# A change to a kernel

A Trainium2 kernel in raw Bass. Each change is traced through the code before it is run; then its result is given, and at the end why.

## The inputs

From the reference program:

~~~python
kernel_name = 'mk_decoder_preln_d2_seqx_r8_9543f6'
~~~

The reference program's inputs, by name, type and shape:

~~~text
x: float32 [8, 128, 256]
ctx_2048: float32 [8, 128, 256]
itok_BxS_0_1023: int32 [8, 128]
L0_attn_w_query: float32 [256, 2048]
L0_attn_wkv_a: float32 [256, 128]
L0_attn_wkv_b: float32 [64, 3072]
L0_attn_kv_norm_w: float32 [64]
L0_attn_out_proj_w: float32 [2048, 256]
L0_xattn_W_kvc: float32 [256, 64]
L0_xattn_W_dq: float32 [256, 96]
L0_xattn_W_uq: float32 [96, 2048]
L0_xattn_W_qr: float32 [96, 1024]
L0_xattn_W_uk: float32 [64, 2048]
L0_xattn_W_kr: float32 [64, 64]
L0_xattn_W_uv: float32 [64, 2048]
L0_xattn_W_o: float32 [2048, 256]
L0_ffn_gate_w: float32 [32, 256]
L0_ffn_gate_b: float32 [32]
L0_ffn_w_gate: float32 [32, 256, 128]
L0_ffn_b_gate: float32 [32, 128]
L0_ffn_w_up: float32 [32, 256, 128]
L0_ffn_b_up: float32 [32, 128]
L0_ffn_w_down: float32 [32, 128, 256]
L0_ffn_b_down: float32 [32, 256]
L1_attn_norm_w: float32 [256]
L1_attn_in_proj_w: float32 [1024, 256]
L1_attn_conv_w: float32 [512, 1, 4]
L1_attn_conv_b: float32 [512]
L1_attn_x_proj_w: float32 [33, 512]
L1_attn_dt_w: float32 [512, 1]
L1_attn_dt_b: float32 [512]
L1_attn_A_log: float32 [512, 16]
L1_attn_D_param: float32 [512]
L1_attn_out_proj_w: float32 [256, 512]
L1_xattn_w: float32 [256]
L1_xattn_u: float32 [256]
L1_ffn_w1: float32 [1024, 256]
L1_ffn_w2: float32 [256, 1024]
~~~

## The kernel

This version passes the check below. Parts that the changes do not touch are left out, as marked.

~~~python
import concourse.bass as bass
from concourse import mybir
from contextlib import ExitStack
fp32 = mybir.dt.float32
bf16 = mybir.dt.bfloat16
i32 = mybir.dt.int32
u32 = mybir.dt.uint32
ALU = mybir.AluOpType
ACT = mybir.ActivationFunctionType
AX = mybir.AxisListType
P = 128
NB = 8
D = 256
DC = D // P
T = NB * P
H = 16
R = 64
GH = 4
NG = H // GH
QC = 96
# ... lines 21 to 23 left out
I = 128
# ... lines 25 to 27 left out
CT = DI // P
ST = 16
KCONV = 4
PAD = KCONV - 1
INNER = 1024
IC = INNER // P
NEG = -1.0e30
MAGIC = 12582912.0
LN_EPS = 1e-5
class Chain:
    def __init__(self, eng, sem):
        self.eng, self.sem, self.base, self.n = eng, sem, 0, 0
    def mark(self, ins):
        ins.then_inc(self.sem, 1)
        self.n += 1
    def wait(self):
        self.eng.wait_ge(self.sem, self.base + self.n)
    def link(self, ins):
        self.mark(ins)
        self.wait()
    def enter(self, i, per):
        self.before, self.per = self.n, per
        self.base, self.n = self.n + i * per, 0
    def leave(self, rounds):
        assert self.n == self.per, (self.n, self.per)
        self.base, self.n = 0, self.before + rounds * self.per
def decoder(nc, a, out):
    ctx = ExitStack()
    with ctx:
        def sem(name):
            return nc.alloc_semaphore(name=name)
        WORDS = 53200
        arena = ctx.enter_context(nc.sbuf_tensor("arena", [P, WORDS], fp32))
        ps = ctx.enter_context(nc.psum_tensor("ps", [P, 8, 512], fp32))
# ... lines 62 to 64 left out
        psb = ps[:, :, :].bitcast(bf16)
        def view(at, n, pat=None, dt=fp32, parts=P, **dims):
            assert at + n <= WORDS, (at, n)
            v = arena[0:parts, at:at + n]
            if dt is not fp32:
                v = v.bitcast(dt)
            return v.rearrange(pat, **dims) if pat else v
# ... lines 72 to 75 left out
        at = 6144
# ... lines 77 to 86 left out
        ident_b = view(at, 64, dt=bf16); at += 64
        stats = view(at, NB * 6, "p (b k) -> p b k", b=NB); at += NB * 6
        mv = view(at, NB * 2, "p (b k) -> p b k", b=NB); at += NB * 2
        var_eps = view(at, NB); at += NB
        scales = view(at, 2 * NB, "p (e b) -> p e b", e=2); at += 2 * NB
        rstd, both = scales[:, 0], scales[:, 1]
        mean_rstd = view(at, NB); at += NB
        roots = view(at, 2 * NB, "p (e b) -> p e b", e=2); at += 2 * NB
        neg_half = view(at, 1); at += 1
        kv_norm = view(at, 1); at += 1
        assert at <= 9216
        W0 = 9216
# ... lines 99 to 103 left out
        for name, base, kc, cw in (("A", A0, P, DC), ("X", X0, QC, 1)):
            o = base
            L = {"kc": kc, "chunks": cw}
# ... lines 107 to 137 left out
        class Norm:
            def __init__(self, tag, parts=((0, NB),), banks=(0, 1)):
                self.parts, self.banks = parts, banks
                self.stats_in = sem(tag + "_stats_in")
                self.var_ready = sem(tag + "_var_ready")
                self.rstd_ready = sem(tag + "_rstd_ready")
                self.h_ready = sem(tag + "_h_ready")
# ... lines 145 to 148 left out
            def dve_variance(self, eng, k=0):
                eng.wait_ge(self.stats_in, self.parts[k][1])
                for b in range(*self.parts[k]):
                    eng.bn_aggr(mv[:, b, :], stats[:, b, :]).then_inc(self.var_ready, 1)
            def dve_begin(self, eng, k):
                for b in range(*self.parts[k]):
                    self.dve_stats(eng, b)
                self.dve_variance(eng, k)
            def dve_end(self, eng, k):
                eng.wait_ge(self.rstd_ready, 2 * k + 2)
                eng.wait_ge(self.var_ready, self.parts[k][1])
                for b in range(*self.parts[k]):
                    eng.tensor_scalar(h[:, b, :], x[:, b, :], mv[:, b, 0:1], rstd[:, b:b + 1], ALU.subtract,
                                      ALU.mult).then_inc(self.h_ready, 1)
            def dve(self, eng, begun=False):
                if not begun:
                    for b in range(NB):
                        self.dve_stats(eng, b)
# ... lines 167 to 186 stand in the diff
                    if b % 2 == 0 and b >= 4:
                        eng.wait_ge(self.hT_ready, b // 2 - 1)
                    for c in range(DC):
                        at = (b % 2) * D + c * P
                        t = eng.transpose(ps[:, self.banks[(b // 2) % 2], at:at + P], h[:, b, c * P:(c + 1) * P], ident)
                    if b % 2:
                        t.then_inc(self.hT_done, 1)
            def act(self, eng, scale=None, pairs=(0, NB // 2), into=None):
                for k in range(*pairs):
                    eng.wait_ge(self.hT_done, k + 1)
                    src = ps[:, self.banks[k % 2], :].rearrange("p (b c t) -> p c b t", b=2, c=DC)
                    dst = hT[:, :, k * D:(k + 1) * D].rearrange("p c (b t) -> p c b t", b=2)
                    if into:
                        for c in range(DC):
                            t = eng.activation(into[c][:, 2 * k:2 * k + 2, 1:], src[:, c], ACT.Copy)
                        t.then_inc(self.hT_ready, 1)
                    elif scale is None:
                        eng.activation(dst, src, ACT.Copy).then_inc(self.hT_ready, 1)
                    else:
                        for c in range(DC):
                            t = eng.activation(dst[:, c], src[:, c], ACT.Copy, scale=scale[:, c:c + 1])
                        t.then_inc(self.hT_ready, 1)
        class Keys:
            def __init__(self, tag, banks):
                self.banks = banks
                self.raw = sem(tag + "_key_raw")
                self.parts = sem(tag + "_key_parts")
                self.turned = sem(tag + "_key_turned")
# ... lines 215 to 265 left out
        def act_key_root(eng, K, half):
            eng.wait_ge(K.ssq, half + 1)
            eng.activation(keytmp[0:R, half, :], ps[0:R, half, :], ACT.Sqrt, bias=rms_eps[0:R, :],
                           scale=1.0 / R).then_inc(K.root, 1)
        def act_key_place(eng, L, K, half, latent=False):
# ... lines 271 to 284 left out
        def loaded(eng, *names):
            for n in names:
                eng.wait_ge(loads[n][0], loads[n][1])
# ... lines 288 to 294 left out
        VO_BANK = (5, 6, 0, 1)
        voX_done, voX_out = sem("voX_done"), sem("voX_out")
        normA = Norm("nA")
        LA, LX = layer["A"], layer["X"]
        ABSX_BANK = (6, 2)
# ... lines 300 to 308 left out
        with nc.Block() as block:
            @block.sync
            def _(eng):
# ... lines 312 to 339 left out
            def _(eng):
# ... lines 341 to 362 left out
            def _(eng):
# ... lines 364 to 391 left out
                for n in (1, 3):
                    dst, src = vo_pair("A", n, VO_BANK[n])
# ... lines 394 to 396 left out
            def _(eng):
                for half in range(2):
                    act_key_latent(eng, LX, keysX, half)
                def absorbed(c):
                    eng.wait_ge(absA_done, c + 1)
                    dst = LA["wq"][:, c].rearrange("p (q e) m -> p q (e m)", e=2)
# ... lines 403 to 483 left out
        SLOTS_A = len(order)
# ... lines 485 to 526 left out
        stats_in, var_ready, eps_ready, rstd_ready = sem("stats_in"), sem("var_ready"), sem("eps_ready"), sem("rstd_ready")
        h_ready, hT_done, hT_ready = sem("h_ready"), sem("hT_done"), sem("hT_ready")
        small_done, small_ready = sem("latents_or_logits_done"), sem("latents_or_logits")
        top_ready, topi_ready, tokens_out = sem("top_ready"), sem("topi_ready"), sem("tokens_out")
        BANK_O = {"A": 7, "X": 6}
        SCALE = {"A": float(P) ** -0.5, "X": float(VH + R) ** -0.5}
        with nc.Block() as block:
            @block.sync
            def _(eng):
                eng.wait_ge(voX_done, 4)
                for e in range(0, E, 8):
                    for c in range(DC):
                        load(eng, "wgu", wgu[:, c, e:e + 8], a["E_gu"][:, c, e:e + 8])
                down_sent = False
                for b in range(NB):
                    if not down_sent and last_of["X", b] > last_of["A", NB - 1]:
                        eng.wait_ge(o_done, last_of["A", NB - 1] + 1)
                        load(eng, "wdn", wdn, a["E_dn"])
                        load(eng, "bias", bias_gu, a["E_bias"])
                        load(eng, "bias_dn", bias_dn, a["E_bias_dn"])
                        down_sent = True
                    eng.wait_ge(h_ready, end_no["X", b] + 1)
                    eng.dma_start(hd[b * P:(b + 1) * P], h[:, b]).then_inc(tokens_out, 16)
            @block.tensor
            def _(eng):
                def queries(i):
                    name, b, g = slots[i]
                    L = layer[name]
# ... lines 555 to 850 left out
            def _(eng):
                eng.iota(iotaJ, pattern=[[1, NBLK]], base=0, channel_multiplier=0,
                         allow_small_or_imprecise_dtypes=True).then_inc(s_iota, 1)
                eng.iota(iotaT, pattern=[[0, 1]], base=0, channel_multiplier=1,
                         allow_small_or_imprecise_dtypes=True).then_inc(s_iota, 1)
                eng.iota(iotaP, pattern=[[1, P]], base=0, channel_multiplier=0,
                         allow_small_or_imprecise_dtypes=True).then_inc(s_iota, 1)
                eng.wait_ge(tokens_out, 16 * NB)
# ... lines 859 to 901 left out
            def _(eng):
                eng.wait_ge(neg_top, 1)
                eng.activation(gw, gw, ACT.Exp).then_inc(w_exp, 1)
                eng.wait_ge(s_iota, 2)
                for k in range(2):
                    ns = slice(HM * k, HM * (k + 1))
                    eng.wait_ge(blk_ready, k + 1)
                    eng.activation(id_blk[:, 0, ns], at_blk[:, ns], ACT.Copy, scale=iotaT).then_inc(id_ready, 1)
                    for b in range(NB // 2 * k, NB // 2 * (k + 1)):
                        ns = slice(b * TOPK, (b + 1) * TOPK)
                        eng.activation(id_blk[:, 1, ns], at_blk[:, ns], ACT.Copy, scale=float(b)).then_inc(id_ready, 1)
            @block.tensor
            def _(eng):
                for n in range(NB * TOPK):
                    if n % HM == 0:
                        eng.wait_ge(id_ready, (NB // 2 + 1) * (n // HM + 1))
                    if n % 8 == 0:
                        eng.wait_ge(at_ready, n + 8)
                    t = eng.matmul(ps[:, 6, 0:2 * NBLK], at_pos[:, n], id_blk[:, :, n],
                                   start=n == 0, stop=n == NB * TOPK - 1)
                t.then_inc(map_done, 1)
                eng.wait_ge(owner_ready, 1)
                eng.matmul(ps[0:1, 7, 0:NBLK], owner, ident[:, 0:NBLK], start=True, stop=True).then_inc(map_done, 1)
# ... lines 925 to 939 left out
        w_out = view(44420, 1024, "p (k m) -> p k m", k=CT)
# ... lines 941 to 951 left out
        with nc.Block() as block:
            @block.gpsimd
            def _(eng):
                for s in range(RUNS):
                    u = s % 4
                    if s >= 4:
                        eng.wait_ge(xT_done, s - 3)
                    eng.indirect_dma_start(xin[:, u], None, hd,
                                           bass.IndirectOffsetOnAxis(ap=tok_i[:, s:s + 1].bitcast(u32), axis=0)
                                           ).then_inc(x_in[u], 16)
            @block.sync
            def _(eng):
                eng.wait_ge(spread_step, 2)
                load(eng, "w1", w1, a["F_w1"])
                load(eng, "w2", w2, a["F_w2"])
                load(eng, "vecs", vecs, a["M_vec"])
                load(eng, "w_in", w_in, a["M_in"])
                load(eng, "w_bc", w_bc, a["M_bc"])
                load(eng, "w_out", w_out, a["M_out"])
                for s in range(RUNS):
                    u = s % 4
                    eng.wait_ge(y_ready, s + 1)
                    eng.dma_start(ys[s * P:(s + 1) * P, :], yout[:, u]).then_inc(y_out[u], 16)
                for u in range(4):
                    eng.wait_ge(y_out[u], 16 * ((RUNS + 3 - u) // 4))
            @block.tensor
            def _(eng):
                def turn(s):
                    d, u = s % 2, s % 4
                    eng.wait_ge(x_in[u], 16 * (s // 4) + 16)
                    if s >= 2:
                        eng.wait_ge(xT_ready, s - 1)
                    for c in range(DC):
                        t = eng.transpose(ps[:, d, c * P:(c + 1) * P], xin[:, u, c * P:(c + 1) * P], ident)
                    t.then_inc(xT_done, 1)
# ... lines 987 to 999 left out
                def down(s):
                    d = s % 2
                    e = eng.snap(e_down, min_val=0, max_val=E - 1)
                    eng.wait_ge(act_ready, s + 1)
                    if s >= 2:
                        eng.wait_ge(y_ready, s - 1)
                    eng.matmul(ps[:, 6 + d, 0:D], act_[:, d], wdn[:, bass.ds(e, 1), :].rearrange("p a m -> p (a m)"),
                               start=True, stop=True).then_inc(dn_done, 1)
# ... lines 1008 to 1029 left out
            def _(eng):
# ... lines 1031 to 1075 left out
            def _(eng):
# ... lines 1077 to 1126 left out
        w1q = view(o, 1024, "p (k m) -> p k m", dt=bf16, k=DC); o += 1024
        w2q = view(o, 1024, "p (k m) -> p k m", dt=bf16, k=IC); o += 1024
        wab, wcl, wsc = view(o, 2), view(o + 2, 2), view(o + 4, 2)
# ... lines 1130 to 1133 left out
        HALVES = ((0, NB // 2), (NB // 2, NB))
# ... lines 1135 to 1139 left out
        def scales_in(eng, ch, k):
            some = slice(*HALVES[k])
# ... lines 1142 to 1146 left out
        def scales_root(eng, k):
            some = slice(*HALVES[k])
            eng.wait_ge(roots_in, k + 1)
            eng.activation(roots[:, :, some], roots[:, :, some], ACT.Sqrt).then_inc(roots_ready, 1)
        def scales_out(eng, ch, k):
            some = slice(*HALVES[k])
# ... lines 1153 to 1167 left out
        HB = NB // 2
# ... lines 1169 to 1173 left out
        yg = view(o, 4096, "p (c t) -> p c t", c=CT); o += 4096
# ... lines 1175 to 1205 left out
        SLOTS = CT * ST
# ... lines 1207 to 1210 left out
        Csb = [view(33792, 1024), view(34816, 1024), yg[:, 2], yg[:, 3]]
# ... lines 1212 to 1214 left out
        dBuT_done, dA_ready, h_ready = sem("scan_dBuT"), sem("scan_dA"), sem("scan_h")
        hC_ready, hC_last, y_done = sem("scan_hC"), sem("scan_hC_last"), sem("scan_y")
        dA_zero, y_gated = sem("scan_dA_zero"), sem("scan_gated")
# ... lines 1218 to 1222 left out
        def direct(s):
            return state(s) % ST in DIRECT
        def direct_before(s):
# ... lines 1226 to 1234 stand in the diff
            @block.sync
            def _(eng):
                for k in range(2):
                    eng.wait_ge(bcf_ready, k + 1)
                    eng.dma_start(half(c_rows, k), half(bcf[2 * E + ST:3 * E], k)).then_inc(c_stored, 16)
                eng.wait_ge(c_stored, 32)
                eng.wait_ge(z_done, 2 * CT)
                for i in range(2 * ST):
                    if i >= 4:
                        eng.wait_ge(hC_ready, 2 * (i - 4) + 2)
                    n = i % ST
                    eng.dma_start(Csb[i % 4], c_rows[n:n + 1, :].to_broadcast([P, T])).then_inc(c_in[i % 4], 16)
            @block.tensor
            def _(eng):
                def project(m, bank, k):
                    for c in range(DC):
                        t = eng.matmul(ps[:, bank, :], w_in[:, c, m * P:(m + 1) * P], half(hT[:, c], k),
# ... lines 1252 to 1258 left out
                def bc_dt(k):
                    for n, c in enumerate(XC_ORDER[k]):
# ... lines 1261 to 1305 left out
                def turn_dtu(c):
# ... lines 1307 to 1313 left out
                    for b in range(NB):
                        at = (b % 4) * P
                        t = eng.transpose(ps[:, r + b // 4, at:at + P], dtu[:, c, b * P:(b + 1) * P], ident)
                    t.then_inc(dtuT_done, 1)
                def dBu_in(s):
# ... lines 1319 to 1328 left out
                    for b in range(NB):
                        at = (b % 4) * P
                        t = eng.transpose(psD[d][:, b // 4, at:at + P], sT[:, j % 2, b, k * P:(k + 1) * P], ident)
                    t.then_inc(dBuT_done, 1)
                def skip_term(s):
                    c, k = channels(s), s % 2
                    if c >= 2:
                        eng.wait_ge(y_gated, k + 1)
# ... lines 1337 to 1340 left out
                def y_sum(s):
# ... lines 1342 to 1344 left out
                    if s == SLOTS - 1:
# ... lines 1346 to 1355 left out
                for s in range(SLOTS + 2):
                    if s == 0:
                        eng.wait_ge(btok_ready, 1)
                    if s + 1 < SLOTS:
                        dBu_in(s + 1)
                    if s == 0:
                        turn_dtu(0)
                        turn_dtu(1)
                    if s == 2:
# ... lines 1365 to 1378 stand in the diff
                eng.activation(sel[0:3 * E], id3[0:3 * E].unsqueeze(2).to_broadcast([3 * E, E, P]), ACT.Copy).then_inc(sel_ready, 1)
                for k, w in enumerate((w1, w2)):
                    loaded(eng, f"w{k + 1}")
                    eng.activation(magnitude[:, k], w.rearrange("p k m -> p (k m)"), ACT.Abs,
                                   accum_out=wab[:, k:k + 1]).then_inc(wab_ready, 1)
                loaded(eng, "vecs")
                w0 = KCONV * (CT - 1)
                for j in range(KCONV):
                    eng.activation(diagW[:, j], ident, ACT.Copy, scale=cw[:, w0 + j:w0 + j + 1]).then_inc(diag_in, 1)
                for c in range(CT):
                    eng.activation(diagD[:, c], ident, ACT.Copy, scale=Dp[:, c:c + 1]).then_inc(diag_in, 1)
                def xi(n, k):
                    m = n
                    eng.wait_ge(xi_done, CT * k + n + 1)
                    if m < CT - 1:
                        last = KCONV * m + KCONV - 1
                        eng.activation(half(xc[:, m], k), ps[:, XI_BANK[k][m], :], ACT.Identity, bias=cb[:, m:m + 1],
                                       scale=cw[:, last:last + 1])
                    eng.activation(padded[m][:, k * HB:(k + 1) * HB, PAD:], ps[:, XI_BANK[k][m], :].rearrange(tq, b=HB),
                                   ACT.Copy).then_inc(xi_ready, 1)
# ... lines 1399 to 1407 left out
                def bc_rows(k):
                    eng.wait_ge(proj_done, k + 1)
                    eng.activation(half(bcf[0:3 * E + 1], k), ps[0:3 * E + 1, PROJ_BANK[k], :],
                                   ACT.Copy).then_inc(bcf_ready, 1)
                def magnitudes(k):
                    eng.wait_ge(dt_done, k + 1)
                    for c in range(CT):
                        eng.activation(half(dtu[:, c], k), ps[:, k, :], ACT.Abs, bias=dtb[:, c:c + 1],
                                       scale=dtw[:, c:c + 1]).then_inc(abs_ready, 1)
# ... lines 1417 to 1497 left out
            def _(eng):
# ... lines 1499 to 1511 left out
                def conv(c, k):
                    acc = half(xc[:, c], k).rearrange(tq, b=HB)
                    src = padded[c][:, k * HB:(k + 1) * HB]
# ... lines 1515 to 1617 left out
            def _(eng):
# ... lines 1619 to 1628 left out
                some = slice(*HALVES[1])
# ... lines 1630 to 1652 left out
                for s in range(SLOTS - 1):
                    i = state(s)
                    eng.wait_ge(h_ready, s + 1)
# ... lines 1656 to 1659 left out
        o = W0
# ... lines 1661 to 1663 left out
        names = ("wp", "op", "sv", "sn", "zv", "zn", "ev", "tmp", "qp", "pp", "den", "num")
        W = {}
        for k, n in enumerate(names):
            W[n] = []
            for c in range(DC):
                if o + T + 8 > W0 + 16384 and o < W0 + 20480:
                    o = W0 + 20480
                W[n].append(view(o, T + 8)); o += T + 8
        assert o <= 51104, o
        op_done, op_ready = sem("out_proj_done"), sem("out_proj_added")
        normW = Norm("nW", parts=HALVES)
        normF = Norm("nF", parts=HALVES)
# ... lines 1676 to 1681 left out
        yw_ready, yT_done, xw_ready = sem("wkv_y"), sem("wkv_T_done"), sem("wkv_added")
        BIG = 1.0e38
        tb = "p (b t) -> p b t"
# ... lines 1685 to 1701 stand in the diff
                    for c in range(DC):
                        at = (b % 4) * P
                        t = eng.transpose(ps[:, K_BANK[c] + b // 4, at:at + P], h[:, b, c * P:(c + 1) * P], ident)
                    t.then_inc(kT_done, 1)
                for b in range(NB):
                    if b == 0:
                        eng.wait_ge(yw_ready, DC)
                    if b >= 4:
                        eng.wait_ge(xw_ready, b - 3)
# ... lines 1711 to 1716 stand in the diff
                for c in range(DC):
                    eng.tensor_copy(W["wp"][c][:, 0:T], wkv_w[:, c:c + 1].to_broadcast([P, T])).then_inc(edges, 1)
                for c in range(DC):
# ... lines 1720 to 1727 left out
                loaded(eng, "vT")
                for c in range(DC):
                    eng.wait_ge(e2_ready, c + 1)
# ... lines 1731 to 1737 stand in the diff
                    w = {n: W[n][c][:, 0:T] for n in names}
                    r = 4 * c
                    eng.wait_ge(s_ready, c + 1)
                    eng.wait_ge(edges, 5 * DC)
                    eng.activation(w["sn"], w["sv"], ACT.Relu, scale=-1.0).then_inc(relu_step, 1)
                    eng.wait_ge(relu_step, r + 1)
                    eng.activation(w["sv"], w["sv"], ACT.Relu).then_inc(relu_step, 1)
                    eng.activation(two_banks(A2_BANK[c]), w["sn"], ACT.Exp, scale=-1.0).then_inc(a2_ready, 1)
                    eng.wait_ge(relu_step, r + 2)
                    eng.activation(w["sv"], w["sv"], ACT.Exp, scale=-1.0).then_inc(e2_ready, 1)
                    eng.wait_ge(z_ready2, c + 1)
                    eng.activation(w["zn"], w["zv"], ACT.Relu, scale=-1.0).then_inc(relu_step, 1)
                    eng.wait_ge(relu_step, r + 3)
                    eng.activation(w["zv"], w["zv"], ACT.Relu).then_inc(relu_step, 1)
                    eng.activation(w["zn"], w["zn"], ACT.Exp, scale=-1.0).then_inc(e1_ready, 1)
# ... lines 1753 to 1755 left out
                    eng.activation(two_banks(A1_BANK[c]), w["zv"], ACT.Exp, scale=-1.0).then_inc(a1_ready, 1)
                for c in range(DC):
                    w = {n: W[n][c][:, 0:T] for n in names}
                    eng.wait_ge(den_ready, c + 1)
# ... lines 1760 to 1772 stand in the diff
                    if b == NB // 2:
                        normW.dve_variance(eng, 0)
                normW.dve_variance(eng, 1)
# ... lines 1776 to 1790 left out
                for c in range(DC):
# ... lines 1792 to 1795 left out
                    ch.mark(eng.tensor_tensor_scan(W["qp"][c][:, 1:T + 1], a2, w["sv"], 0.0, ALU.mult, ALU.add))
# ... lines 1797 to 1804 left out
                    eng.tensor_tensor(w["num"], a1, w["tmp"], ALU.add).then_inc(num_ready, 1)
# ... lines 1806 to 1813 left out
                for b in range(NB + 1):
                    if b < NB:
                        eng.wait_ge(yT_done, b + 1)
                        eng.tensor_tensor(x[:, b], x[:, b], ps[:, 4 + b % 4, 0:D], ALU.add).then_inc(xw_ready, 1)
                    if b:
                        eng.wait_ge(xw_ready, b)
                        normF.dve_stats(eng, b - 1)
# ... lines 1821 to 1899 stand in the diff
                                                 ALU.add).then_inc(x_ready, 1)
# ... lines 1901 to 1982 stand in the diff
    from concourse import mybir as _mybir
    from concourse.bass_utils import run_bass_kernel_spmd as _run
    g = {k: np.asarray(v) for k, v in inputs.items()}
# ... lines 1986 to 1988 left out
    def chunked(w, parts=P):
        return w.reshape(-1, parts, w.shape[-1]).transpose(1, 0, 2)
# ... lines 1991 to 1996 left out
    for name, f in (("A", fA), ("X", fX)):
        ang = (pos[None, :] * f[idx][:, None]).astype(np.float32).astype(np.float64)
        c, s = np.cos(ang).astype(np.float32), (np.sin(ang) * sign[:, None]).astype(np.float32)
        one = np.ones_like(c)
        put("cos" + name, np.stack([np.concatenate([one, c]), np.concatenate([c, one])], 1))
        put("sin" + name, np.concatenate([s, s]))
    put("x", g["x"].transpose(1, 0, 2))
    put("ctxT", chunked(g["ctx_2048"].reshape(T, D).T))
    put("seg", g["itok_BxS_0_1023"].T)
    wq = g["L0_attn_w_query"].reshape(D, H, 2, R)
    put("A_qnT", wq[:, :, 0].reshape(D, H // 2, 2, R).transpose(2, 3, 1, 0).reshape(P, H // 2, D))
# ... lines 2008 to 2053 left out
~~~

## The check

Each version is built for the chip and then run in the instruction-level simulator with its race detector on. The run must end, and the outputs must be finite and agree with the reference within bounds. A version can fail by a data race, a semaphore race, a deadlock, NaN or inf, wrong values, a read of memory that it has not written, or a refusal by the build. The simulator fills memory that was never written with NaN and refuses most reads of bytes that still belong to an earlier tile.

## Change 1, to the kernel above

~~~diff
--- before.py
+++ after.py
@@ -167,20 +167,28 @@
                     self.dve_variance(eng)
                 for k in range(len(self.parts)):
                     self.dve_end(eng, k)
+            def pool_half(self, eng, k):
+                first, end = self.parts[k]
+                some = slice(first, end)
+                eng.wait_ge(self.var_ready, end)
+                eng.tensor_scalar(var_eps[:, some], mv[:, some, 1], LN_EPS, None, ALU.add).then_inc(self.rstd_ready, 1)
+                eng.wait_ge(self.rstd_ready, 2 * k + 1)
+                eng.tensor_tensor(rstd[:, some], var_eps[:, some], neg_half.to_broadcast([P, end - first]),
+                                  ALU.pow).then_inc(self.rstd_ready, 1)
             def pool(self, eng):
-                for k, (first, end) in enumerate(self.parts):
-                    some = slice(first, end)
-                    eng.wait_ge(self.var_ready, end)
-                    eng.tensor_scalar(var_eps[:, some], mv[:, some, 1], LN_EPS, None, ALU.add).then_inc(self.rstd_ready, 1)
-                    eng.wait_ge(self.rstd_ready, 2 * k + 1)
-                    eng.tensor_tensor(rstd[:, some], var_eps[:, some], neg_half.to_broadcast([P, end - first]),
-                                      ALU.pow).then_inc(self.rstd_ready, 1)
-            def pool_mean_square(self, eng, step, dst):
-                eng.wait_ge(self.rstd_ready, 2 * len(self.parts))
-                eng.tensor_tensor(dst, rstd, rstd, ALU.mult).then_inc(step, 1)
-                eng.wait_ge(step, 1)
-                eng.tensor_tensor(dst, dst, mv[:, :, 1], ALU.mult).then_inc(step, 1)
-                eng.wait_ge(step, 2)
+                for k in range(len(self.parts)):
+                    self.pool_half(eng, k)
+            def pool_inverse_rms(self, eng, k, step, ms, dst):
+                some = slice(*self.parts[k])
+                eng.wait_ge(self.rstd_ready, 2 * k + 2)
+                eng.tensor_tensor(ms[:, some], rstd[:, some], rstd[:, some], ALU.mult).then_inc(step, 1)
+                eng.wait_ge(step, 4 * k + 1)
+                eng.tensor_tensor(ms[:, some], ms[:, some], mv[:, some, 1], ALU.mult).then_inc(step, 1)
+                eng.wait_ge(step, 4 * k + 2)
+                eng.tensor_scalar(ms[:, some], ms[:, some], 1e-24 / D, None, ALU.max).then_inc(step, 1)
+                eng.wait_ge(step, 4 * k + 3)
+                eng.tensor_tensor(dst[:, some], ms[:, some], neg_half.to_broadcast([P, some.stop - some.start]),
+                                  ALU.pow).then_inc(step, 1)
             def pe(self, eng, tiles=(0, NB)):
                 for b in range(*tiles):
                     eng.wait_ge(self.h_ready, b + 1)
@@ -1226,9 +1234,10 @@
             return sum(direct(r) for r in range(s))
         def turned_before(i):
             return sum(r % ST not in DIRECT for r in range(i))
+        OUT_BANK = (4, 5, 6, 7, 0, 1, 2, 3)
         def out_project(eng, b, tiles):
             for c in tiles:
-                t = eng.matmul(ps[:, 4 + b % 4, 0:D], yg[:, c, b * P:(b + 1) * P], w_out[:, c, :],
+                t = eng.matmul(ps[:, OUT_BANK[b], 0:D], yg[:, c, b * P:(b + 1) * P], w_out[:, c, :],
                                start=c == 0, stop=c == CT - 1)
             return t
         with nc.Block() as block:
@@ -1365,14 +1374,13 @@
                         turn_dtu(2)
                         turn_dtu(3)
                         eng.wait_ge(diag_in, KCONV + CT)
-                    if s == SLOTS:
-                        loaded(eng, "w_out")
-                        eng.wait_ge(y_gated, 2)
-                        eng.wait_ge(h_ready, SLOTS)
-                        for b in range(4):
-                            out_project(eng, b, (0, 1))
                     if s >= 2:
                         y_sum(s - 2)
+                loaded(eng, "w_out")
+                eng.wait_ge(y_gated, 2)
+                eng.wait_ge(h_ready, SLOTS)
+                for b in range(4):
+                    out_project(eng, b, (0, 1))
             @block.scalar
             def _(eng):
                 eng.wait_ge(id3_ready, 1)
@@ -1685,17 +1693,49 @@
         def two_banks(r):
             return ps[:, r:r + 2, :].rearrange("p k m -> p (k m)")
         K_BANK, A2_BANK, A1_BANK = (0, 2), (4, 0), (6, 2)
+        o = W0
+        hq = view(o, 1024, "p (b f) -> p b f", dt=bf16, b=NB); o += 1024
+        hqT = view(o, 1024, "p (b k t) -> p b k t", dt=bf16, b=NB, k=DC); o += 1024
+        g1 = view(o, 2048, "p (d f) -> p d f", d=2); o += 2048
+        g2 = view(o, 2048, "p (d f) -> p d f", d=2); o += 2048
+        gq = view(o, 1024, "p (d f) -> p d f", dt=bf16, d=2); o += 1024
+        gqT = view(o, 1024, "p (d k t) -> p d k t", dt=bf16, d=2, k=IC); o += 1024
+        tv = view(o, 64, "p (n b) -> p n b", b=NB); o += 64
+        hn = view(o, 2048, "p (b f) -> p b f", b=NB); o += 2048
+        ss1, am1, r1, sc1, f1 = (tv[:, k] for k in range(5))
+        tv2 = view(o, 64, "p (n b) -> p n b", b=NB); o += 64
+        ss2, am2, r2, sc2, f2 = (tv2[:, k] for k in range(5))
+        s_f = sem("ffn_step")
+        r1_ready, hq_ready = sem("r1_ready"), sem("hq_ready")
+        hqT_done, hqT_ready, up_done = sem("hqT_done"), sem("hqT_ready"), sem("up_done")
+        g1_ready, g2_ready, ss2_ready, r2_ready, gq_ready = (sem("g1_ready"), sem("g2_ready"), sem("ss2_ready"),
+                                                             sem("r2_ready"), sem("gq_ready"))
+        gqT_done, gqT_ready, down_done, x_ready, stored = (sem("gqT_done"), sem("gqT_ready"), sem("down_done"),
+                                                           sem("x_ready"), sem("out_stored"))
+        TURNS = (((0, 2), psb[:, 0, 0:512]), ((2, 6), psb[:, 1, 0:1024]), ((6, 8), psb[:, 0, 512:1024]))
+        LAST_BANK = (6, 0)
+        def quant_scales(eng, ch, am, r, sc, f, w_clip):
+            ch.link(eng.tensor_tensor(f, am, r, ALU.mult))
+            ch.link(eng.tensor_scalar(f, f, 1e-5, 1.0 / 127.0, ALU.max, ALU.mult))
+            ch.link(eng.reciprocal(sc, f))
+            ch.link(eng.tensor_scalar(f, f, w_clip, None, ALU.mult))
+        def quantise(eng, ch, dst, src, tmp, r, sc):
+            ch.link(eng.tensor_scalar(tmp, src, r, sc, ALU.mult, ALU.mult))
+            ch.link(eng.tensor_scalar(tmp, tmp, MAGIC, MAGIC + 127.0, ALU.add, ALU.min))
+            return eng.tensor_scalar(dst, tmp, -MAGIC, -128.0, ALU.add, ALU.max)
         with nc.Block() as block:
             @block.sync
             def _(eng):
                 load(eng, "uw", wkv_u, a["W_u"])
                 load(eng, "uw", wkv_w, a["W_w"])
                 load(eng, "vT", vT, a["ctxT"])
+                for b in range(NB):
+                    eng.wait_ge(x_ready, b + 1)
+                    eng.dma_start(out[:, b], x[:, b]).then_inc(stored, 16)
+                eng.wait_ge(stored, 16 * NB)
             @block.tensor
             def _(eng):
                 for b in range(NB):
-                    if b >= 4:
-                        eng.wait_ge(op_ready, b - 3)
                     out_project(eng, b, range(2 if b < 4 else 0, CT)).then_inc(op_done, 1)
                 for b in range(NB):
                     eng.wait_ge(normW.h_ready, b + 1)
@@ -1711,6 +1751,62 @@
                     for c in range(DC):
                         t = eng.transpose(ps[:, 4 + b % 4, c * P:(c + 1) * P], W["num"][c][:, b * P:(b + 1) * P], ident)
                     t.then_inc(yT_done, 1)
+                def turn(k):
+                    (first, end), bank = TURNS[k]
+                    eng.wait_ge(hq_ready, end)
+                    if k == 2:
+                        eng.wait_ge(hqT_ready, 1)
+                    for b in range(first, end):
+                        for c in range(DC):
+                            at = (b - first) * D + c * P
+                            t = eng.transpose(bank[:, at:at + P], hq[:, b, c * P:(c + 1) * P], ident_b)
+                    t.then_inc(hqT_done, 1)
+                def up_(b):
+                    d = b % 2
+                    eng.wait_ge(hqT_ready, 1 + (b >= 2) + (b >= 6))
+                    if b >= 2:
+                        eng.wait_ge(g1_ready, b - 1)
+                    for half in range(2):
+                        for k in range(DC):
+                            t = eng.matmul(ps[:, 2 + 2 * d + half, :], hqT[:, b, k], w1q[:, k, half * 512:(half + 1) * 512],
+                                           start=k == 0, stop=k == DC - 1)
+                    t.then_inc(up_done, 1)
+                def down(b):
+                    d = b % 2
+                    eng.wait_ge(gq_ready, b + 1)
+                    if b:
+                        eng.wait_ge(gqT_ready, b)
+                    for k in range(IC):
+                        t = eng.transpose(psb[:, 6, k * P:(k + 1) * P], gq[:, d, k * P:(k + 1) * P], ident_b)
+                    t.then_inc(gqT_done, 1)
+                    eng.wait_ge(gqT_ready, b + 1)
+                    if b:
+                        eng.wait_ge(x_ready, b)
+                    for k in range(IC):
+                        t = eng.matmul(ps[:, 7, 0:D], gqT[:, d, k], w2q[:, k, :], start=k == 0, stop=k == IC - 1)
+                    t.then_inc(down_done, 1)
+                turn(0)
+                up_(0)
+                turn(1)
+                turn(2)
+                for b in range(NB):
+                    if b + 1 < NB:
+                        up_(b + 1)
+                    if b:
+                        down(b - 1)
+                eng.wait_ge(gqT_ready, NB - 1)
+                for n in range(2):
+                    eng.wait_ge(gq_ready, NB + n)
+                    for k in range(4 * n, 4 * n + 4):
+                        t = eng.transpose(psb[:, LAST_BANK[n], (k - 4 * n) * P:(k - 4 * n + 1) * P],
+                                          gq[:, (NB - 1) % 2, k * P:(k + 1) * P], ident_b)
+                    t.then_inc(gqT_done, 1)
+                eng.wait_ge(x_ready, NB - 1)
+                for n in range(2):
+                    eng.wait_ge(gqT_ready, NB + n)
+                    for k in range(4 * n, 4 * n + 4):
+                        t = eng.matmul(ps[:, 7, 0:D], gqT[:, (NB - 1) % 2, k], w2q[:, k, :], start=k == 0, stop=k == IC - 1)
+                t.then_inc(down_done, 1)
             @block.gpsimd
             def _(eng):
                 loaded(eng, "uw")
@@ -1731,7 +1827,14 @@
                     eng.tensor_tensor(W["ev"][c][:, 0:T], W["sv"][c][:, 0:T], vT[:, c], ALU.mult).then_inc(ev_ready, 1)
                     eng.wait_ge(e1_ready, c + 1)
                     eng.tensor_tensor(W["tmp"][c][:, 0:T], W["zn"][c][:, 0:T], vT[:, c], ALU.mult).then_inc(tmp_ready, 1)
-                normF.pool(eng)
+                for k in range(len(HALVES)):
+                    normF.pool_half(eng, k)
+                    normF.pool_inverse_rms(eng, k, r1_ready, ss1, r1)
+                for b in range(NB):
+                    eng.wait_ge(ss2_ready, b + 1)
+                    eng.tensor_scalar(ss2[:, b:b + 1], ss2[:, b:b + 1], 1e-24, 1.0 / INNER, ALU.max, ALU.mult).then_inc(r2_ready, 1)
+                    eng.wait_ge(r2_ready, 2 * b + 1)
+                    eng.tensor_tensor(r2[:, b:b + 1], ss2[:, b:b + 1], neg_half, ALU.pow).then_inc(r2_ready, 1)
             @block.scalar
             def _(eng):
                 for c in range(DC):
@@ -1760,13 +1863,45 @@
                     eng.activation(w["sn"], w["den"], ACT.Ln).then_inc(ln_ready, 1)
                     eng.wait_ge(ln_ready, c + 1)
                     eng.activation(w["sn"], w["sn"], ACT.Exp, scale=-1.0).then_inc(inv_ready, 1)
+                def turned(k):
+                    (first, end), bank = TURNS[k]
+                    eng.wait_ge(hqT_done, k + 1)
+                    eng.activation(hqT[:, first:end], bank.rearrange("p (b k t) -> p b k t", k=DC, t=P),
+                                   ACT.Copy).then_inc(hqT_ready, 1)
+                def inner_turned(b):
+                    eng.wait_ge(gqT_done, b + 1)
+                    if b >= 2:
+                        eng.wait_ge(down_done, b - 1)
+                    eng.activation(gqT[:, b % 2], psb[:, 6, :].rearrange("p (k t) -> p k t", k=IC),
+                                   ACT.Copy).then_inc(gqT_ready, 1)
+                turned(0)
+                for b in range(NB):
+                    d = b % 2
+                    eng.wait_ge(up_done, b + 1)
+                    eng.activation(g1[:, d], ps[:, 2 + 2 * d:4 + 2 * d, :].rearrange("p k m -> p (k m)"), ACT.Gelu,
+                                   scale=f1[:, b:b + 1]).then_inc(g1_ready, 1)
+                    eng.wait_ge(g1_ready, b + 1)
+                    if b >= 2:
+                        eng.wait_ge(gq_ready, b - 1)
+                    eng.activation(g2[:, d], g1[:, d], ACT.Gelu).then_inc(g2_ready, 1)
+                    eng.wait_ge(g2_ready, b + 1)
+                    eng.activation(g1[:, d], g2[:, d], ACT.Square, accum_out=ss2[:, b:b + 1]).then_inc(ss2_ready, 1)
+                    if b < 2:
+                        turned(b + 1)
+                    if b:
+                        inner_turned(b - 1)
+                for n in range(2):
+                    eng.wait_ge(gqT_done, NB + n)
+                    eng.activation(gqT[:, (NB - 1) % 2, 4 * n:4 * n + 4],
+                                   psb[:, LAST_BANK[n], 0:512].rearrange("p (k t) -> p k t", k=4),
+                                   ACT.Copy).then_inc(gqT_ready, 1)
             @block.vector
             def _(eng):
                 ch = Chain(eng, s_w)
                 for b in range(NB + 1):
                     if b < NB:
                         eng.wait_ge(op_done, b + 1)
-                        eng.tensor_tensor(x[:, b], x[:, b], ps[:, 4 + b % 4, 0:D], ALU.add).then_inc(op_ready, 1)
+                        eng.tensor_tensor(x[:, b], x[:, b], ps[:, OUT_BANK[b], 0:D], ALU.add).then_inc(op_ready, 1)
                     if b:
                         eng.wait_ge(op_ready, b)
                         normW.dve_stats(eng, b - 1)
@@ -1821,79 +1956,40 @@
                     if b == NB // 2:
                         normF.dve_variance(eng, 0)
                 normF.dve_variance(eng, 1)
-                normF.dve(eng, True)
-        o = W0
-        hq = view(o, 1024, "p (b f) -> p b f", dt=bf16, b=NB); o += 1024
-        hqT = view(o, 1024, "p (b k t) -> p b k t", dt=bf16, b=NB, k=DC); o += 1024
-        g1 = view(o, 2048, "p (d f) -> p d f", d=2); o += 2048
-        g2 = view(o, 2048, "p (d f) -> p d f", d=2); o += 2048
-        gq = view(o, 1024, "p (d f) -> p d f", dt=bf16, d=2); o += 1024
-        gqT = view(o, 1024, "p (d k t) -> p d k t", dt=bf16, d=2, k=IC); o += 1024
-        tv = view(o, 64, "p (n b) -> p n b", b=NB); o += 64
-        hn = view(o, 2048, "p (b f) -> p b f", b=NB); o += 2048
-        ss1, am1, r1, sc1, f1 = (tv[:, k] for k in range(5))
-        tv2 = view(o, 64, "p (n b) -> p n b", b=NB); o += 64
-        ss2, am2, r2, sc2, f2 = (tv2[:, k] for k in range(5))
-        s_f = sem("ffn_step")
-        r1_ready, hq_ready = sem("r1_ready"), sem("hq_ready")
-        hqT_done, hqT_ready, up_done = sem("hqT_done"), sem("hqT_ready"), sem("up_done")
-        g1_ready, g2_ready, ss2_ready, r2_ready, gq_ready = (sem("g1_ready"), sem("g2_ready"), sem("ss2_ready"),
-                                                             sem("r2_ready"), sem("gq_ready"))
-        gqT_done, gqT_ready, down_done, x_ready, stored = (sem("gqT_done"), sem("gqT_ready"), sem("down_done"),
-                                                           sem("x_ready"), sem("out_stored"))
-        TURNS = (((0, 2), psb[:, 0, 0:512]), ((2, 6), psb[:, 1, 0:1024]), ((6, 8), psb[:, 0, 512:1024]))
-        def quant_scales(eng, ch, am, r, sc, f, w_clip):
-            ch.link(eng.tensor_tensor(f, am, r, ALU.mult))
-            ch.link(eng.tensor_scalar(f, f, 1e-5, 1.0 / 127.0, ALU.max, ALU.mult))
-            ch.link(eng.reciprocal(sc, f))
-            ch.link(eng.tensor_scalar(f, f, w_clip, None, ALU.mult))
-        def quantise(eng, ch, dst, src, tmp, r, sc):
-            ch.link(eng.tensor_scalar(tmp, src, r, sc, ALU.mult, ALU.mult))
-            ch.link(eng.tensor_scalar(tmp, tmp, MAGIC, MAGIC + 127.0, ALU.add, ALU.min))
-            return eng.tensor_scalar(dst, tmp, -MAGIC, -128.0, ALU.add, ALU.max)
-        with nc.Block() as block:
-            @block.sync
-            def _(eng):
-                for b in range(NB):
-                    eng.wait_ge(x_ready, b + 1)
-                    eng.dma_start(out[:, b], x[:, b]).then_inc(stored, 16)
-                eng.wait_ge(stored, 16 * NB)
-            @block.gpsimd
-            def _(eng):
-                normF.pool_mean_square(eng, r1_ready, ss1)
-                eng.tensor_scalar(ss1, ss1, 1e-24 / D, None, ALU.max).then_inc(r1_ready, 1)
-                eng.wait_ge(r1_ready, 3)
-                eng.tensor_tensor(r1, ss1, neg_half.to_broadcast([P, NB]), ALU.pow).then_inc(r1_ready, 1)
-                for b in range(NB):
-                    eng.wait_ge(ss2_ready, b + 1)
-                    eng.tensor_scalar(ss2[:, b:b + 1], ss2[:, b:b + 1], 1e-24, 1.0 / INNER, ALU.max, ALU.mult).then_inc(r2_ready, 1)
-                    eng.wait_ge(r2_ready, 2 * b + 1)
-                    eng.tensor_tensor(r2[:, b:b + 1], ss2[:, b:b + 1], neg_half, ALU.pow).then_inc(r2_ready, 1)
-            @block.vector
-            def _(eng):
-                ch = Chain(eng, s_f)
-                eng.wait_ge(normF.h_ready, NB)
-                ch.link(eng.tensor_reduce(am1, h, AX.X, ALU.max, apply_absolute_value=True))
-                eng.wait_ge(r1_ready, 4)
-                quant_scales(eng, ch, am1, r1, sc1, f1, wcl[:, 0:1])
-                for first, end in ((0, 2), (2, NB)):
+                cf = Chain(eng, s_f)
+                def hidden(first, end):
                     for b in range(first, end):
-                        ch.mark(eng.tensor_scalar(hn[:, b], h[:, b], r1[:, b:b + 1], sc1[:, b:b + 1], ALU.mult, ALU.mult))
-                    ch.wait()
+                        cf.mark(eng.tensor_scalar(hn[:, b], h[:, b], r1[:, b:b + 1], sc1[:, b:b + 1], ALU.mult, ALU.mult))
+                    cf.wait()
                     some = slice(first, end)
-                    ch.link(eng.tensor_scalar(hn[:, some], hn[:, some], MAGIC, MAGIC + 127.0, ALU.add, ALU.min))
+                    cf.link(eng.tensor_scalar(hn[:, some], hn[:, some], MAGIC, MAGIC + 127.0, ALU.add, ALU.min))
                     eng.tensor_scalar(hq[:, some], hn[:, some], -MAGIC, -128.0, ALU.add,
                                       ALU.max).then_inc(hq_ready, end - first)
+                for k, (first, end) in enumerate(HALVES):
+                    some = slice(first, end)
+                    normF.dve_end(eng, k)
+                    eng.wait_ge(normF.h_ready, end)
+                    cf.link(eng.tensor_reduce(am1[:, some], h[:, some], AX.X, ALU.max, apply_absolute_value=True))
+                    eng.wait_ge(r1_ready, 4 * k + 4)
+                    quant_scales(eng, cf, am1[:, some], r1[:, some], sc1[:, some], f1[:, some], wcl[:, 0:1])
+                    if k == 0:
+                        hidden(0, 2)
+                hidden(2, NB)
                 for b in range(NB):
                     d = b % 2
                     one = slice(b, b + 1)
                     eng.wait_ge(g2_ready, b + 1)
-                    ch.link(eng.tensor_reduce(am2[:, one], g2[:, d], AX.X, ALU.max, apply_absolute_value=True))
+                    cf.link(eng.tensor_reduce(am2[:, one], g2[:, d], AX.X, ALU.max, apply_absolute_value=True))
                     eng.wait_ge(r2_ready, 2 * b + 2)
-                    quant_scales(eng, ch, am2[:, one], r2[:, one], sc2[:, one], f2[:, one], wcl[:, 1:2])
+                    quant_scales(eng, cf, am2[:, one], r2[:, one], sc2[:, one], f2[:, one], wcl[:, 1:2])
                     if b >= 2:
                         eng.wait_ge(gqT_done, b - 1)
-                    quantise(eng, ch, gq[:, d], g2[:, d], g2[:, d], r2[:, one], sc2[:, one]).then_inc(gq_ready, 1)
+                    if b < NB - 1:
+                        quantise(eng, cf, gq[:, d], g2[:, d], g2[:, d], r2[:, one], sc2[:, one]).then_inc(gq_ready, 1)
+                    else:
+                        for piece in (slice(0, 512), slice(512, 1024)):
+                            quantise(eng, cf, gq[:, d, piece], g2[:, d, piece], g2[:, d, piece], r2[:, one],
+                                     sc2[:, one]).then_inc(gq_ready, 1)
                     if b:
                         eng.wait_ge(down_done, b)
                         eng.scalar_tensor_tensor(x[:, b - 1], ps[:, 7, 0:D], f2[:, b - 1:b], x[:, b - 1], ALU.mult,
@@ -1901,82 +1997,6 @@
                 eng.wait_ge(down_done, NB)
                 eng.scalar_tensor_tensor(x[:, NB - 1], ps[:, 7, 0:D], f2[:, NB - 1:NB], x[:, NB - 1], ALU.mult,
                                          ALU.add).then_inc(x_ready, 1)
-            @block.scalar
-            def _(eng):
-                def turned(k):
-                    (first, end), bank = TURNS[k]
-                    eng.wait_ge(hqT_done, k + 1)
-                    eng.activation(hqT[:, first:end], bank.rearrange("p (b k t) -> p b k t", k=DC, t=P),
-                                   ACT.Copy).then_inc(hqT_ready, 1)
-                def inner_turned(b):
-                    eng.wait_ge(gqT_done, b + 1)
-                    if b >= 2:
-                        eng.wait_ge(down_done, b - 1)
-                    eng.activation(gqT[:, b % 2], psb[:, 6, :].rearrange("p (k t) -> p k t", k=IC),
-                                   ACT.Copy).then_inc(gqT_ready, 1)
-                turned(0)
-                for b in range(NB):
-                    d = b % 2
-                    eng.wait_ge(up_done, b + 1)
-                    eng.activation(g1[:, d], ps[:, 2 + 2 * d:4 + 2 * d, :].rearrange("p k m -> p (k m)"), ACT.Gelu,
-                                   scale=f1[:, b:b + 1]).then_inc(g1_ready, 1)
-                    eng.wait_ge(g1_ready, b + 1)
-                    if b >= 2:
-                        eng.wait_ge(gq_ready, b - 1)
-                    eng.activation(g2[:, d], g1[:, d], ACT.Gelu).then_inc(g2_ready, 1)
-                    eng.wait_ge(g2_ready, b + 1)
-                    eng.activation(g1[:, d], g2[:, d], ACT.Square, accum_out=ss2[:, b:b + 1]).then_inc(ss2_ready, 1)
-                    if b < 2:
-                        turned(b + 1)
-                    if b:
-                        inner_turned(b - 1)
-                inner_turned(NB - 1)
-            @block.tensor
-            def _(eng):
-                def turn(k):
-                    (first, end), bank = TURNS[k]
-                    eng.wait_ge(hq_ready, end)
-                    if k == 2:
-                        eng.wait_ge(hqT_ready, 1)
-                    for b in range(first, end):
-                        for c in range(DC):
-                            at = (b - first) * D + c * P
-                            t = eng.transpose(bank[:, at:at + P], hq[:, b, c * P:(c + 1) * P], ident_b)
-                    t.then_inc(hqT_done, 1)
-                def up_(b):
-                    d = b % 2
-                    eng.wait_ge(hqT_ready, 1 + (b >= 2) + (b >= 6))
-                    if b >= 2:
-                        eng.wait_ge(g1_ready, b - 1)
-                    for half in range(2):
-                        for k in range(DC):
-                            t = eng.matmul(ps[:, 2 + 2 * d + half, :], hqT[:, b, k], w1q[:, k, half * 512:(half + 1) * 512],
-                                           start=k == 0, stop=k == DC - 1)
-                    t.then_inc(up_done, 1)
-                def down(b):
-                    d = b % 2
-                    eng.wait_ge(gq_ready, b + 1)
-                    if b:
-                        eng.wait_ge(gqT_ready, b)
-                    for k in range(IC):
-                        t = eng.transpose(psb[:, 6, k * P:(k + 1) * P], gq[:, d, k * P:(k + 1) * P], ident_b)
-                    t.then_inc(gqT_done, 1)
-                    eng.wait_ge(gqT_ready, b + 1)
-                    if b:
-                        eng.wait_ge(x_ready, b)
-                    for k in range(IC):
-                        t = eng.matmul(ps[:, 7, 0:D], gqT[:, d, k], w2q[:, k, :], start=k == 0, stop=k == IC - 1)
-                    t.then_inc(down_done, 1)
-                turn(0)
-                up_(0)
-                turn(1)
-                turn(2)
-                for b in range(NB):
-                    if b + 1 < NB:
-                        up_(b + 1)
-                    if b:
-                        down(b - 1)
-                down(NB - 1)
 def kernel(**inputs):
     import numpy as np
     import concourse.bacc as _bacc
~~~

### Trace

1. The hunks in order.
- `Norm`: `pool` becomes a loop over `pool_half`. `pool_mean_square` becomes `pool_inverse_rms`, four increments of `step` per half (`ss1`, `r1`).
- Scan block: `OUT_BANK` gives tiles 4 to 7 banks 0 to 3. The partial projection of tiles 0 to 3 moves behind the last `y_sum`.
- WKV set-up: FFN views from `W0` and FFN semaphores are made earlier; `LAST_BANK = (6, 0)` is new.
- WKV block, sync: the output stores. Tensor: the `op_ready` wait goes, and the FFN stream follows with a split last tile. Pool: halves of `normF`, then `r2`. Scalar: the FFN stream. Vector: `OUT_BANK`, a second chain `cf`, per-half scales.
- The separate FFN block goes, and with it the block boundary before it.

2. Projection banks. Tiles 0 to 3 use banks 4, 5, 6, 7; tiles 4 to 7 use 0, 1, 2, 3. Is the removed `op_ready` wait needed? No bank is written for two tiles, so tile 4 in bank 0 does not meet the Vector read of tile 0 in bank 4. The next writers of banks 0 to 3 are the `K_BANK` transposes, behind `normW.h_ready`. The printed Vector loop adds all eight tiles, waits `op_ready` up to 8, and only afterwards runs `normW.dve_variance(eng, 1)`; the lines that call `dve_end` for `normW` come later and are left out. So the reads of banks 0 to 3 finish before h is written.

3. The moved partial projection. It still waits `y_gated` 2 and `h_ready` `SLOTS`, reads `yg` tiles 0 and 1, and starts banks 4 to 7. Could a later `y_sum` disturb them? It now stands after every `y_sum`, so less follows than before. Tiles 2 and 3 are added in the next block with `start` false. The Trainium skill's PSUM page says a matmul without `first_mm` adds where the bit is set; the starting matmuls set it and no printed write to those banks comes between. No printed earlier instruction waits on this projection, so the move closes no cycle.

4. The overlay. FFN words from 9216: `hq` to 10240, `hqT` to 11264, `g1` to 13312, `g2` to 15360, `gq` to 16384, `gqT` to 17408, `tv` to 17472, `hn` to 19520, `tv2` to 19584. These lie over W tiles wp to zv. With the boundary gone, can a W access still be in flight? The last W readers are the tensor transposes of `W["num"]`, tiles 22 and 23 of the 1032-word sequence. Fifteen tiles fit below `W0 + 16384` if nothing precedes them; the skip sends later ones above `W0 + 20480` = 29696. Left-out lines may push the tiles up, never down, so `num` is clear of 19584.

5. The other W tiles feed `num`. The transposes wait `yw_ready` `DC`. Vector takes `yT_done`, adds to x, then raises `var_ready`; Pool waits 4 before touching `ss1`. Hence Pool's first write into `tv` follows the consumption of sn, zv and the rest through yw_ready, yT_done and var_ready. Vector's first writes to `am1` and `hn` follow all eight `yT_done` waits. ACT's and PE's first writes follow `hq_ready`. The overlay closes on printed waits.

6. Pool counts. For k=0: `rstd_ready` 1, 2; `r1_ready` 1, 2, 3, 4. For k=1: `var_ready` 8, `rstd_ready` 3, 4, `r1_ready` waits 5, 6, 7, ends at 8. Vector waits 4 and 8. Both variances are raised before `dve_end(0)`, so no cycle forms. Pool's second half writes columns 4 to 7 while Vector reads 0 to 3.

7. Vector, first half. `dve_end(0)` writes h[0:4], waits `h_ready` 4, reduces, waits `r1_ready` 4, chains the scales, and `hidden(0, 2)` raises `hq_ready` to 2. Second half: `h_ready` 8, `r1_ready` 8, scales, then `hidden(2, 8)` adds 6. `turn(1)` waiting for 6 and `turn(2)` for 8 are both met. `f1[:, 0:2]` is linked before `hq_ready` 2, which leads to `up_done` 1 and 2. Does the unlinked `hq` write of tiles 0, 1 meet `hidden(2, 8)`? It reads hn[0:2]; the later call writes hn[2:8].

8. PSUM of the FFN inside this block. `turn(0)` writes bank 0 after `hq_ready`, and bank 0 last held `A2_BANK[1]`, read by Vector's scan earlier. `up_` uses banks 2 to 5, `down` 6 and 7; the y transposes in 4 to 7 were all read by the x adds before `hq_ready`. No reader is open.

9. FFN loop, middle trip b=3. Tensor `up_(4)` waits `g1_ready` 3 for banks 2 and 3; `down(2)` waits `gq_ready` 3, `gqT_ready` 2, `x_ready` 2. ACT `inner_turned(2)` waits `gqT_done` 3 and `down_done` 1, freeing slot 0. Vector waits `gqT_done` 2 before rewriting gq slot 1.

10. The last tile. `gq_ready` reaches 7 after b=6, then 8 and 9 for the two pieces. Tensor has `gqT_done` 7 after `down(6)`, waits `gqT_ready` 7, then raises 8 (bank 6) and 9 (bank 0). ACT waits 8 and 9 and raises `gqT_ready` 8, 9. Is bank 6 free? `gqT_ready` 7 is ACT's read of it. Bank 0? ACT did `turned(2)` earlier.

11. ACT writes gqT slot 1 without a `down_done` 6 wait: does it race with `down(5)`? At b=6 Vector waits `down_done` 6 before it can quantise tile 7; gq_ready 8 leads through PE to gqT_done 8. Closed.

12. Bank 7: Vector waits `down_done` 7 after both pieces, adds x[6], raises `x_ready` 7; tensor waits `NB - 1` = 7. The eight matmuls start at k=0 and stop at k=7, and `down_done` becomes 8. Vector then raises `x_ready` 8. `am2`, r2 and f2 are formed on the whole tile, so the pieces share one scale.

13. g2 in place: Vector's quantise follows `r2_ready`, itself behind `ss2_ready` from the Square that reads g2. ACT rewrites a slot after `gq_ready` b-1, which is tile b-2. Both close.

14. Sync: the loads are issued before the first `x_ready` wait, so vT is not held up. Each store reads one finished x tile, and `stored` is waited to 128.

15. Operands: Pool touches only SBUF; PSUM goes through PE, ACT and Vector. The transposes write bf16 in even runs of 128. No new space is taken.

16. The riskiest access is the FFN views laid over W with no block boundary; `yw_ready`, `yT_done` and `var_ready` or `hq_ready` order it. All counts agree, so the forecast is a pass, with slight doubt for the left-out lines.

Verdict before the run: it passes the check (chance of passing: 87 in 100).

### Result

The version passed the check. It also gave the right result on a Trainium2 chip.

## Why change 1 passed

A near version failed with a data race:

~~~text
PsumBankConflict: PSUM bank conflict (core 0): PE WRITE(ps) and the earlier Activation READ(ps) both use PSUM bank 6, partitions 0-31, and nothing orders them: the earlier instruction is Activation instruction #1099 and engine PE is only synchronized with Activation instructions through #1098.
Prior Instruction I-14104 : ACT Activation wait:S[gqT_done]>=8 out=[dt.bfloat16@arena_set+33792:[[106400, 128], [1, 512]]] in=[dt.bfloat16@ps_set+6144:[[8192, 128], [1, 512]], 0, 1, 0] func=ActivationFunctionType.Copy  update:S[gqT_ready]++1
[cut]
~~~

From that version to this one:

~~~diff
--- before.py
+++ after.py
@@ -1714,4 +1714,5 @@
                                                            sem("x_ready"), sem("out_stored"))
         TURNS = (((0, 2), psb[:, 0, 0:512]), ((2, 6), psb[:, 1, 0:1024]), ((6, 8), psb[:, 0, 512:1024]))
+        LAST_BANK = (6, 0)
         def quant_scales(eng, ch, am, r, sc, f, w_clip):
             ch.link(eng.tensor_tensor(f, am, r, ALU.mult))
@@ -1798,5 +1799,6 @@
                     eng.wait_ge(gq_ready, NB + n)
                     for k in range(4 * n, 4 * n + 4):
-                        t = eng.transpose(psb[:, 6, k * P:(k + 1) * P], gq[:, (NB - 1) % 2, k * P:(k + 1) * P], ident_b)
+                        t = eng.transpose(psb[:, LAST_BANK[n], (k - 4 * n) * P:(k - 4 * n + 1) * P],
+                                          gq[:, (NB - 1) % 2, k * P:(k + 1) * P], ident_b)
                     t.then_inc(gqT_done, 1)
                 eng.wait_ge(x_ready, NB - 1)
@@ -1892,5 +1894,5 @@
                     eng.wait_ge(gqT_done, NB + n)
                     eng.activation(gqT[:, (NB - 1) % 2, 4 * n:4 * n + 4],
-                                   psb[:, 6, n * 512:(n + 1) * 512].rearrange("p (k t) -> p k t", k=4),
+                                   psb[:, LAST_BANK[n], 0:512].rearrange("p (k t) -> p k t", k=4),
                                    ACT.Copy).then_inc(gqT_ready, 1)
             @block.vector
~~~

The place most easily broken is the split last tile. PE transposes piece 0 and raises `gqT_done` to 8, which releases ACT's copy of that piece. PE then waits only `gq_ready` 9 before transposing piece 1, and no wait on ACT stands between.

In the near version both pieces used bank 6, in different column halves. The message names I-14104: ACT waiting `gqT_done` >= 8 and reading 512 bf16 elements from offset 6144, the first half of bank 6. The PE write is cut from the message; it is likely piece 1's transpose. The message says PE is synchronized with ACT only through #1098, while the read is #1099.

The deciding rule is in the message and in the Trainium skill's PSUM page: two engines conflict by bank and quadrant, even at disjoint columns.

`LAST_BANK = (6, 0)` sends piece 1 to bank 0, so ACT's read of bank 6 meets no PE write. Bank 6 is free for piece 0, because PE waits `gqT_ready` `NB - 1` = 7, ACT's copy of tile 6. Bank 0 is free as well: its last FFN reader is `turned(2)`, which raises `hqT_ready` to 3, and PE waits for 3 in `up_(6)`. The version also gave the right result on a Trainium2 chip.

The trace in hindsight. The forecast was right. Step 10 decided it: it gave the two pieces banks 6 and 0 and named the earlier ACT reads that free them. It did not state that PE writes piece 1 while ACT may still be reading piece 0, which is the hazard the second bank removes, and for bank 0 it left out PE's wait for `hqT_ready` 3.



Step 2 rested on the left-out `normW` `dve_end` calls. Step 4 assumed that the left-out lines after `o = W0` move the W tiles only upward, and step 5 that left-out W readers feed `num`. The pass bears out that the overlay and the dropped block boundary are ordered in the simulator, and the chip run gave the right result.

To carry over. When a PSUM tile is split so that one engine reads the first piece while PE writes the next, check that the pieces lie in different banks or that a wait orders them; disjoint columns of one bank do not help.
